# A change to a kernel

A Trainium2 kernel in raw Bass. Each change is traced through the code before it is run; then its result is given, and at the end why.

## The inputs

From the reference program:

~~~python
kernel_name = 'mk_decoder_preln_d2_seqx_r4_845cf4'
~~~

The reference program's inputs, by name, type and shape:

~~~text
x: float32 [8, 112, 512]
ctx_512: float32 [8, 375, 128]
L0_attn_Wq: float32 [512, 2048]
L0_attn_bq: float32 [2048]
L0_attn_Wk: float32 [512, 512]
L0_attn_bk: float32 [512]
L0_attn_Wv: float32 [512, 512]
L0_attn_bv: float32 [512]
L0_attn_Wo: float32 [2048, 512]
L0_attn_bo: float32 [512]
L0_attn_sinks: float32 [32]
L0_xattn_Wq: float32 [2048, 512]
L0_xattn_w_kc_q: float32 [16, 128, 384]
L0_xattn_w_kc_kv: float32 [16, 128, 128]
L0_xattn_W_qr: float32 [16, 384, 64]
L0_xattn_W_kr: float32 [16, 128, 64]
L0_xattn_Wo: float32 [512, 2048]
L0_ffn_w_fc: float32 [2048, 512]
L0_ffn_w_proj: float32 [512, 2048]
L1_attn_Wq: float32 [2048, 512]
L1_attn_Wk: float32 [512, 512]
L1_attn_Wv: float32 [512, 512]
L1_attn_Wo: float32 [512, 2048]
L1_xattn_Wq: float32 [512, 512]
L1_xattn_Wkv_expand: float32 [1024, 128]
L1_xattn_Wout: float32 [512, 512]
L1_ffn_Wg: float32 [2, 512, 8]
L1_ffn_bg: float32 [2, 8]
L1_ffn_Wup: float32 [6, 512, 256]
L1_ffn_bup: float32 [6, 256]
L1_ffn_Wsw: float32 [6, 256, 256]
L1_ffn_bsw: float32 [6, 256]
L1_ffn_Wdn: float32 [6, 256, 512]
L1_ffn_bdn: float32 [6, 512]
L1_ffn_Wsu: float32 [512, 512]
L1_ffn_bsu: float32 [512]
L1_ffn_Wsa: float32 [256, 256]
L1_ffn_bsa: float32 [256]
L1_ffn_Wsd: float32 [512, 512]
L1_ffn_bsd: float32 [512]
~~~

## The kernel

This version passes the check below. Parts that the changes do not touch are left out, as marked.

~~~python
from contextlib import ExitStack
from itertools import islice
import numpy as np
import concourse.bass as bass
from concourse import mybir
F = mybir.dt.float32
R = mybir.dt.float32r
A = mybir.AluOpType
ACT = mybir.ActivationFunctionType
AX = mybir.AxisListType
NB, S, D, L = 8, 112, 512, 375
LP = 384
# ... lines 13 to 54 left out
def build(nc, g):
# ... lines 56 to 63 left out
    with ExitStack() as ctx:
# ... lines 65 to 866 left out
                                last.then_inc(*done("pe_q", "k", hp, half, e_))
                    if hp == 7 and half == 0:
                        e.wait_ge(*upon("act_q", "C", 7))
                        x_scores(e, 0)
        def act_q(e):
            for st in range(2, 10):
                if st < 8:
                    key_hi(e, st)
                    key_query_out(e, st)
                if st == 9:
                    e.activation(expo[:, :], C("ones")[:, 0:1], ACT.Exp)
                if st > 1:
                    hp = st - 2
                    for half in range(2):
                        if hp:
                            e.wait_ge(*upon("pe_q", "k", hp - 1, half, 1))
                        e.wait_ge(*upon("pe_q", "q", hp, half))
                        e.activation(qrh[half][:, 0, :], PS[:, 3 + half, 0:HT], ACT.Copy).then_inc(*done("act_q", "qr", hp, half))
                if st <= 8:
                    token_query_hi(e, st - 1)
                if st > 1:
                    hp = st - 2
                    for half in range(2):
                        h = 2 * hp + 1
                        e.wait_ge(*upon("pe_q", "k", hp, half, 1))
                        e.activation(qx_at(half, h), psv(kbank(half, 1, hp)), ACT.Copy).then_inc(*done("act_q", "o", hp, half))
        def dve_q(e):
            for st in range(2, 10):
                if st < 8:
                    key_lo(e, st)
                if st > 1:
                    hp = st - 2
                    for half in range(2):
                        e.wait_ge(*upon("act_q", "qr", hp, half))
                        e.tensor_tensor(qrh[half][:, 1, :], PS[:, 3 + half, 0:HT], qrh[half][:, 0, :].bitcast(F),
                                        A.subtract).then_inc(*done("dve_q", "qr", hp, half))
                if st <= 8:
                    token_query_lo(e, st - 1)
                if st > 1:
                    hp = st - 2
                    for half in range(2):
                        if hp == 7 and half:
                            x_largest(e, 0)
                        h = 2 * hp
                        e.wait_ge(*upon("pe_q", "k", hp, half, 0))
                        e.tensor_copy(qx_at(half, h), psv(kbank(half, 0, hp))).then_inc(*done("dve_q", "o", hp, half))
                for b in range(NB)[st - 2 + (st > 4):st - 1 + (st > 3)]:
                    rotate_columns(e, b)
        def pool_q(e):
            e.wait_ge(*upon("sp_ct", 1))
            e.wait_ge(*upon("sp_ck", 1))
            for b in range(NB):
                rotate_rows(e, b)
            for i in range(2):
                e.tensor_scalar(kxh[i][:, L:L + 1], C("ones")[:, 0:1], 0.0, None, A.mult)
                last = e.tensor_scalar(kxl[i][:, L:L + 1], C("ones")[:, 0:1], 0.0, None, A.mult)
            last.then_inc(*done("pool_x", "pad"))
            keys_parts(e, 0)
            query_parts(e, 0, 0)
        UX = 64
        def keys_parts(e, b):
            e.wait_ge(*upon("dve_ctx", "k", b if b == 0 else NB - 1))
            if b > 1:
                e.wait_ge(*upon("pe_x", "sc", 8 * b - 9))
            e.tensor_copy(kxh[b % 2][:, 0:L], kvT[:, b, :]).then_inc(*done("pool_x", "kh", b))
            e.wait_ge(*upon("pool_x", "kh", b))
            e.tensor_tensor(kxl[b % 2][:, 0:L], kvT[:, b, :], kxh[b % 2][:, 0:L].bitcast(F), A.subtract).then_inc(*done("pool_x", "k", b))
        def tiles(u):
            return range(2 * (u % 4), min(2 * (u % 4) + 2, 7))
        def slot_of(s):
            return QO[:, 8 * (s % 2) + s // 2, :, :].rearrange("p h s -> p (h s)")
        def query_parts(e, s, i):
            q = slot_of(s)[:, (0, 512)[i]:(512, 896)[i]]
            if s < 2 or s == 8:
                hp, half = (2 + i, 0) if s == 0 else (6 + i, 0) if s == 1 else (7, 1)
                e.wait_ge(*upon("dve_q", "o", hp, half))
                e.wait_ge(*upon("act_q", "o", hp, half))
            if s:
                e.wait_ge(*upon("pe_x", "sc", 4 * s - 3 + 2 * i))
            e.tensor_copy(qxh[i][:, :], q).then_inc(*done("pool_x", "qh", s, i))
# ... lines 947 to 958 stand in the diff
                    e.wait_ge(*upon("dve_x", "rx", u))
                    x_share(e, u).then_inc(*done("pool_x", "p", u))
                if st == 6:
                    rest_w(e, piece["ox", 0][0])
            for i in range(1, 3):
                rest_w(e, piece["ox", i][0])
        def x_share(e, u):
            k, n = u % 4, len(tiles(u))
            return e.tensor_tensor(Sx[k][:, 0:n, 0:L], Sx[k][:, 0:n, 0:L], rx[:, k, 0:n].unsqueeze(2).to_broadcast([P, n, L]), A.mult)
        def x_scores(e, u):
            b, bank, i = u // 8, 2 * (u % 2), u % 4 // 2
            if u % 8 == 0:
                e.wait_ge(*upon("pool_x", "k", b))
            e.wait_ge(*upon("pool_x", "q", u // 4, i))
            if u > 1:
                e.wait_ge(*upon("act_x", "exp", u - 2))
            for t in tiles(u):
                o = t % 4 * 128
                last = mm3(e, PS[:, bank + t % 2, 0:L + 1], qxh[i][:, o:o + 128], qxl[i][:, o:o + 128], kxh[b % 2][:, :],
                           kxl[b % 2][:, :], True, True)
            last.then_inc(*done("pe_x", "sc", u))
        def x_largest(e, u):
            bank, n = 2 * (u % 2), len(tiles(u))
            e.wait_ge(*upon("pe_x", "sc", u))
            e.tensor_reduce(nm[:, u % 4, 0:n], PS[:, bank:bank + n, 0:L], AX.X, A.max, negate=True).then_inc(*done("dve_x", "nm", u))
        def x_values(e, s, j0, j1):
            b = s // 2
            if j0 == 0:
                e.wait_ge(*upon("dve_x", "t", 4 * s + 3))
                e.wait_ge(*upon(f"sp_v4{b % 2}", b, 3))
                if s:
                    e.wait_ge(*upon("act_x", "o", s - 1))
                else:
                    for half in range(2):
                        e.wait_ge(*upon("dve_q", "o", 7, half))
                        e.wait_ge(*upon("act_q", "o", 7, half))
            for j in range(j0, j1):
                for r in range(4):
                    p = slice(32 * r, 32 * r + 32)
                    last = e.matmul(PS[:, 4 + r, 0:224], V4[b % 2][p, j, :], TX[s % 2][p, :, 32 * j:32 * j + 32], start=j == 0,
                                    stop=j == LP // 32 - 1)
            if j1 == LP // 32:
                last.then_inc(*done("pe_x", "pv", s))
        def pe_x(e):
            for st in range(UX + 4):
                s, k = st // 4, st % 4
                if 0 < st < UX:
                    x_scores(e, st)
                if s > 1 and k < 2:
                    x_values(e, s - 2, 4 + 4 * k, 8 + 4 * k)
                if 0 < s <= UX // 4 and k == 3:
                    x_values(e, s - 1, 0, 4 if s < UX // 4 else 12)
                if st == UX:
                    e.wait_ge(*upon("act_x", "exp", UX - 2))
                    value_of(e, 0)
            e.wait_ge(*upon("act_x", "exp", UX - 1))
            value_of(e, 1)
            e.wait_ge(*upon("act_mag", 15))
            e.matmul(PS[:, 2, 0:16], C("ones"), gam[:, :, 8:16], start=True, stop=True).then_inc(*done("pe_thr"))
        def act_x(e):
            def out(s):
                e.wait_ge(*upon("pe_x", "pv", s))
                e.activation(slot_of(s).rearrange("p (t r q) -> p r t q", t=7, r=4),
                             PS[:, 4:8, 0:224].rearrange("p r (t q) -> p r t q", t=7), ACT.Copy).then_inc(*done("act_x", "o", s))
            for st in range(UX + 3):
                s, k = st // 4, st % 4
                if k == 2 and s > 1:
                    out(s - 2)
                if st < UX:
                    bank = 2 * (st % 2)
                    if st > 3:
                        e.wait_ge(*upon("dve_x", "t", st - 4))
                    e.wait_ge(*upon("dve_x", "nm", st))
                    for i in range(len(tiles(st))):
                        last = e.activation(Sx[k][:, i, 0:L], PS[:, bank + i, 0:L], ACT.Exp, bias=nm[:, k, i:i + 1], scale=1.0,
                                            accum_out=sx[:, k, i:i + 1])
# ... lines 1035 to 1049 stand in the diff
            value_hi(e, 1)
            for c in range(4):
                ox_hi(e, c, 1)
        def dve_x(e):
            for st in range(UX + 2):
                if 0 < st < UX:
                    x_largest(e, st)
                if 0 <= st - 1 < UX:
                    u = st - 1
                    k, n = u % 4, len(tiles(u))
                    e.wait_ge(*upon("act_x", "exp", u))
                    e.reciprocal(rx[:, k, 0:n], sx[:, k, 0:n]).then_inc(*done("dve_x", "rx", u))
                if st == 1:
                    e.wait_ge(*upon("pool_ctx", "k", NB - 1))
                    e.wait_ge(*upon("pe_q", "k", 7, 1, 1))
                    for i in range(4):
                        e.memset(Sx[i][:, :, L:LP], 0.0).then_inc(*done("dve_x", "pad", i))
                if st > 1:
                    u = st - 2
                    s = u // 4
                    if u % 4 == 0 and s > 1:
                        e.wait_ge(*upon("pe_x", "pv", s - 2))
                    if u % 4 == 3:
                        e.wait_ge(*upon("dve_x", "rx", u))
                        x_share(e, u).then_inc(*done("dve_x", "p", u))
                        e.wait_ge(*upon("dve_x", "p", u))
                    else:
                        e.wait_ge(*upon("pool_x", "p", u))
                    if u < 4:
                        e.wait_ge(*upon("dve_x", "pad", u))
                    for i, t in enumerate(tiles(u)):
                        last = e.transpose(TX[s % 2][:, t, :], Sx[u % 4][:, i, :])
                    last.then_inc(*done("dve_x", "t", u))
                if st in (56, 58, 60, 62):
                    ox_lo(e, (st - 56) // 2, 0)
            value_lo(e, 0)
            value_lo(e, 1)
            threshold(e)
            for c in range(4):
                ox_lo(e, c, 1)
        OX = 16
        first_ox = piece["ox", 0][0]
        def ox_batches(c, part):
            return (0, NB) if c > 3 else (6 * part, 6 + 2 * part)
        def ox_src(c, part):
            b0, b1 = ox_batches(c, part)
            return QO[:, 8 * (c // 8) + b0:8 * (c // 8) + b1, c % 8, :]
        def ox_part(hl, c, part):
            b0, b1 = ox_batches(c, part)
            return XT[:, hl, c % 4, :].rearrange("p (b s) -> p b s", b=NB)[:, b0:b1, :]
        def ox_hi(e, c, part=1):
            e.wait_ge(*upon("act_x", "o", 2 * ox_batches(c, part)[1] - 1))
            if c > 3:
                e.wait_ge(*upon("pe_ox", "c", c - 4))
            elif part == 0:
                e.wait_ge(*upon("act_mag", 15))
            e.activation(ox_part(0, c, part), ox_src(c, part), ACT.Copy).then_inc(*done("act_ox", "hi", c, part))
        def ox_lo(e, c, part=1):
            e.wait_ge(*upon("act_ox", "hi", c, part))
            e.tensor_tensor(ox_part(1, c, part), ox_src(c, part), ox_part(0, c, part).bitcast(F),
                            A.subtract).then_inc(*done("dve_ox", "lo", c, part))
        def value_bank(j):
            return PS[:, j if j < 2 else 7, :]
        def value_of(e, j):
            k = first_ox + j
            w = has_w(e, k)
            if j == 2:
                e.wait_ge(*upon("act_x", "o", UX // 4 - 1))
            elif j > 2:
                e.wait_ge(*upon("dve_ox", "v", j - 1))
            mm3(e, value_bank(j), w[:, 0, 0:128], w[:, 1, 0:128], w[:, 0, 128:640], w[:, 1, 128:640], True,
                True).then_inc(*done("pe_ox", "v", j))
            freed[k] = "pe_ox", "v", j
        def value_hi(e, j):
            e.wait_ge(*upon("pe_ox", "v", j))
            e.wait_ge(*(upon("pe_ox", "c", j - 4) if j > 3 else upon("dve_x", "t", UX - 1) if j < 3 else
                        upon("pe_x", "pv", UX // 4 - 1)))
            e.activation(VX[j % 4][:, 0, :], value_bank(j), ACT.Copy).then_inc(*done("act_ox", "v", j))
        def value_lo(e, j):
            e.wait_ge(*upon("act_ox", "v", j))
# ... lines 1130 to 1209 left out
        def pe_ox(e):
# ... lines 1211 to 1214 left out
            for c in range(OX - 4):
                e.wait_ge(*upon("dve_ox", "lo", c, 1 if c else 0))
                e.wait_ge(*upon("dve_ox", "v", c))
                for t in range(NT):
# ... lines 1219 to 1224 left out
                    if c == 0 and t == 4:
                        e.wait_ge(*upon("act_x", "o", UX // 4 - 1))
# ... lines 1227 to 1245 left out
        def act_ox(e):
            round_w(e, first_ox + 3)
            for c in range(OX):
                if c < OX - 3:
                    round_w(e, first_ox + c + 4)
                for j in values_at(c):
                    value_hi(e, j)
# ... lines 1253 to 2298 left out
                        add(G, [t])
                        if G == 7 and t:
                            lo(t - 1)
        def pool_moe(e):
            def next_w(k):
                if k + 3 < len(order):
                    rest_w(e, k + 3)
            for G in range(16):
                next_w(up_piece(G))
                if G % 8 == 0:
                    e.wait_ge(*upon("dve_g", "eq", G // 8))
                next_w(sw_piece(G))
                if G % 8 == 1:
                    e.wait_ge(*upon("act_g", "first", G // 8))
                    e.tensor_tensor(gw3[:, :, 8:16], gw[:, :, :], gw3[:, :, 0:8].bitcast(F), A.subtract).then_inc(*done("pool_g", "rest", G // 8))
                if G % 8:
                    next_w(dn_piece(G - 1))
                if G == 1:
                    for t in range(NT):
                        e.wait_ge(*upon("dve_ln", "lne", t, "xn"))
                        e.tensor_tensor(x[:, t, :], x[:, t, :], RES[:, t, :], A.add).then_inc(*done("pool_m", "x", t))
                if G % 8 == 7:
                    next_w(dn_piece(G))
        def sync(e):
            flat = g["x"].rearrange("b s d -> (b s) d")
            def rows(t):
                e.dma_start(x[:, t, :], flat[t * P:(t + 1) * P, :]).then_inc(*landed(f"sp_x{t}"))
            def magnitude(q):
                m = "wpj" if q > 7 else "wfc"
                e.wait_ge(*(upon("act_mag", q - 4) if q > 3 else upon("pe_q", "q", 7, 1)))
                e.dma_start(wsum[q % 4][:, :], g[m][:, q % 8 * 1024:q % 8 * 1024 + 1024]).then_inc(*landed(f"sp_ws{q % 4}", q))
            def weights(m, j):
                out = raw[m][0][:, 2 * j:2 * j + 2, :] if m == 0 or j < 7 else raw[m][1][:, :, :]
                src = g["wpj" if m else "wfc"][:, j * 1024:j * 1024 + 1024].rearrange("p (k n) -> p k n", k=2)
                e.dma_start(out, src).then_inc(*landed(f"sp_raw{m}{j}"))
            rows(0)
            e.dma_start(cst[:, 0:P], g["cst"][:, 0:P]).then_inc(*landed("sp_ident"))
            rows(1)
            load(e, 0)
            load(e, 1)
            rows(2)
            rows(3)
            load(e, 2)
            rows(4)
            e.dma_start(bv[:, :], g["bob"][:, 1, :]).then_inc(*landed("sp_bv"))
            rows(5)
            rows(6)
            load(e, 3)
            e.dma_start(cst[:, P:], g["cst"][:, P:]).then_inc(*landed("sp_cst"))
            e.dma_start(sml[:, :], g["sml"]).then_inc(*landed("sp_sml"))
            load(e, 4)
            e.dma_start(bo[0:S, :], g["bob"][:, 0, :]).then_inc(*landed("sp_bob", "first"))
            e.dma_start(bo[S:P, :], g["bob"][0:P - S, 0, :]).then_inc(*landed("sp_bob"))
            for k in range(5, 18):
                load(e, k)
            o, n = SMALL["bg"]
            e.wait_ge(*upon("sp_sml"))
            b, m = SMALL["bdn"]
            for i in range(2):
                e.dma_start(sml[8 * i + 8:8 * i + 16, b:b + m], g["sml"][0:8, b:b + m]).then_inc(*landed("sp_again", i))
            e.dma_start(sml[S:P, o:o + n], g["sml"][0:P - S, o:o + n]).then_inc(*landed("sp_fix", 0))
            o, n = CONST["tri"]
            e.wait_ge(*upon("sp_cst"))
            e.dma_start(cst[S:P, o:o + n], g["cst"][0:P - S, o:o + n]).then_inc(*landed("sp_fix", 1))
            e.wait_ge(*upon("pe_a0", "pv", U0 - 1))
            e.dma_start(tabT[:, :, :], g["tabT"]).then_inc(*landed("sp_ct", 0))
            e.dma_start(tabK[:, :, :, :], g["tabK"]).then_inc(*landed("sp_ct", 1))
            e.dma_start(kvT[:, :, :], g["ctxT"]).then_inc(*landed("sp_ck", 0))
            e.dma_start(kvr[:, :, :, :], g["ctxK"]).then_inc(*landed("sp_ck", 1))
            for k in range(18, first_ox + 3):
                load(e, k)
            e.wait_ge(*upon("pool_ctx", "k", NB - 1))
            for c in range(3):
                e.dma_start(rotated[:, c * 125:c * 125 + 125, :].rearrange("b p d -> p b d"), kvr[:, c, :, :]).then_inc(*landed("sp_rot", c))
            e.dma_start(rotated[:, L:LP, :].rearrange("b p d -> p b d"), kvr[0:LP - L, 0, :, :]).then_inc(*landed("sp_rot", 3))
            e.wait_ge(*upon("sp_rot", 3))
            def replicate(b):
                if b > 1:
                    e.wait_ge(*upon("pe_x", "pv", 2 * b - 3))
                for r in range(4):
# ... lines 2379 to 2387 stand in the diff
                    replicate(q // 2)
            load(e, first_ox + 4)
            load(e, first_ox + 5)
            e.wait_ge(*upon("pe_x", "pv", UX // 4 - 1))
            for j in range(4):
                weights(0, j)
            load(e, first_ox + 6)
            for j in range(4, 8):
                weights(0, j)
                if j % 2:
                    load(e, first_ox + 5 + j // 2)
            weights(1, 7)
            load(e, first_ox + 9)
            e.wait_ge(*upon("dve_ox", "lo", 7, 1))
            for j in range(7):
                weights(1, j)
                if j % 2:
                    load(e, first_ox + 10 + j // 2)
            for k in range(first_ox + 13, first_ox + 18):
                load(e, k)
            kc = piece["o1", 6][0]
            for k in range(first_ox + 18, kc):
                load(e, k)
            e.wait_ge(*upon("pe_a1", "pv", U1 - 1))
            e.dma_start(kc_[:, :, :], g["ctxT"][:, :, 0:S]).then_inc(*landed("sp_kc"))
            for k in range(kc, len(order)):
                load(e, k)
            flat = g["out"].rearrange("b s d -> (b s) d")
            for t in range(NT):
                e.wait_ge(*upon("dve_m", "sum", 15, t))
                e.dma_start(flat[t * P:(t + 1) * P, :], x[:, t, :]).then_inc(*landed("sp_out", t))
            e.wait_ge(*upon("sp_out", NT - 1))
        def tensor(e):
            for stage in (pe_proj0, pe_att0, pe_o0, pe_q, pe_x, pe_ox, pe_ffn, pe_proj1, pe_att1, pe_o1, pe_q2, pe_att2, pe_o2,
                          pe_moe):
                stage(e)
        def scalar(e):
            for stage in (act_proj0, act_att0, act_o0, act_q, act_x, act_ox, act_ffn, act_proj1, act_att1, act_o1, act_q2,
                          act_att2, act_o2, act_moe):
                stage(e)
        def vector(e):
            for stage in (dve_proj0, dve_att0, dve_o0, dve_q, dve_x, dve_ox, dve_ffn, dve_proj1, dve_att1, dve_o1, dve_q2,
                          dve_att2, dve_o2, dve_moe):
                stage(e)
        def gpsimd(e):
            for stage in (pool_proj0, pool_att0, pool_o0, pool_q, pool_x, pool_ox, pool_ffn, pool_proj1, pool_att1, pool_o1, pool_q2, pool_att2,
                          pool_o2, pool_moe):
                stage(e)
        counting = Counting()
        for program in (tensor, scalar, vector, gpsimd, sync):
            program(counting)
        count.clear()
        live[0] = True
        block = ctx.enter_context(nc.Block())
        @block.sync
        def _(e):
            sync(e)
        @block.tensor
        def _(e):
            tensor(e)
        @block.scalar
        def _(e):
            scalar(e)
        @block.vector
        def _(e):
            vector(e)
        @block.gpsimd
        def _(e):
            gpsimd(e)
def tables():
    f = np.float32
    t = np.arange(L, dtype=f)
    c = np.zeros((128, NCONST), f)
    def put(name, a):
        o, n = CONST[name]
        c[0:a.shape[0], o:o + a.shape[1]] = a
    put("ident", np.eye(128, dtype=f))
    inv = f(1.0) / f(10000.0) ** (np.arange(0, 64, 2, dtype=f) / f(64))
    fr = t[:S, None] * inv[None, :]
    put("cos0", np.tile(np.cos(fr).T, (4, 1)).astype(f))
    put("sin0", np.tile(np.sin(fr).T, (4, 1)).astype(f))
    inv = f(1.0) / f(10000.0) ** (np.arange(0, 128, 2, dtype=f) / f(128))
    fr = t[:, None] * inv[None, :]
    cos, sin = np.repeat(np.cos(fr), 2, axis=1).astype(f), np.repeat(np.sin(fr), 2, axis=1).astype(f)
# ... lines 2472 to 2490 left out
    st = np.zeros((len(where), 128, PW), f)
# ... lines 2492 to 2579 left out
~~~

## The check

Each version is built for the chip and then run in the instruction-level simulator with its race detector on. The run must end, and the outputs must be finite and agree with the reference within bounds. A version can fail by a data race, a semaphore race, a deadlock, NaN or inf, wrong values, a read of memory that it has not written, or a refusal by the build. The simulator fills memory that was never written with NaN and refuses most reads of bytes that still belong to an earlier tile. The race detector takes semaphore waits and drains, with what follows from them, as order. Queue order serves between TensorE's matmuls and transposes, except in the row-tile case below; on another engine it does not order a compute instruction's write after an earlier compute instruction's read, whatever the distance. It also counts as data races, when nothing orders them, two engines on one PSUM bank and 32-partition quadrant, reads included; two matmuls from different row tiles of one tiling mode into one bank and quadrant; and two Pool instructions in which different Q7 cores both read or both write the same 16 partitions, the cores being counted from each operand's start partition. A wait on an engine's compute instruction covers its earlier compute instructions. Most reads of SBUF or PSUM bytes last written under another tensor's name are refused, padding included.

## Change 1, to the kernel above

~~~diff
--- before.py
+++ after.py
@@ -947,12 +947,13 @@
             e.wait_ge(*upon("pool_x", "qh", s, i))
             e.tensor_tensor(qxl[i][:, :], q, qxh[i][:, :].bitcast(F), A.subtract).then_inc(*done("pool_x", "q", s, i))
         def pool_x(e):
+            keys_parts(e, 1)
             for st in range(UX + 1):
                 if st % 4 == 0 and st < UX:
                     query_parts(e, st // 4, 1)
-                if st % 4 == 2 and st + 2 < UX:
+                if st % 4 == 1 and st + 3 < UX:
                     query_parts(e, st // 4 + 1, 0)
-                if st % 8 == 4 and st // 8 + 1 < NB:
+                if st and st % 8 == 0 and st // 8 + 1 < NB:
                     keys_parts(e, st // 8 + 1)
                 if st % 4:
                     u = st - 1
@@ -1035,15 +1036,14 @@
                     last.then_inc(*done("act_x", "exp", st))
                 if st == 4:
                     round_w(e, piece["ox", 0][0])
-                if st % 3 == 2 and 1 <= st // 3 <= 16:
-                    q = st // 3 - 1
+                if st % 3 == 2 and 2 <= st // 3 <= 17:
+                    q = st // 3 - 2
                     e.wait_ge(*upon(f"sp_ws{q % 4}", q))
                     e.activation(wsum[q % 4][:, :], wsum[q % 4][:, :], ACT.Abs,
                                  accum_out=gam[:, q // 8, 8 + q % 8:9 + q % 8]).then_inc(*done("act_mag", q))
                 if st in (55, 57, 59, 61):
                     ox_hi(e, (st - 55) // 2, 0)
-                if st == UX + 1:
-                    value_hi(e, 0)
+            value_hi(e, 0)
             round_w(e, piece["ox", 1][0])
             out(UX // 4 - 1)
             round_w(e, piece["ox", 2][0])
@@ -2379,9 +2379,10 @@
                     e.dma_start(V4[b % 2][32 * r:32 * r + 32, :, :],
                                 rotated[b, :, :].rearrange("(j c) d -> c j d", c=32)).then_inc(*landed(f"sp_v4{b % 2}", b, r))
             replicate(0)
-            replicate(1)
             for q in range(16):
                 magnitude(q)
+                if q == 1:
+                    replicate(1)
                 if q == 4:
                     load(e, first_ox + 3)
                 if q > 4 and q % 2 == 1 and q // 2 < NB:
~~~

### Trace

1. Hunks in order.
- `pool_x`: `keys_parts(e, 1)` moves to the top. `query_parts(s+1, 0)` moves from st%4==2 to st%4==1. `keys_parts(b)` for b≥2 moves from st=8b-12 to st=8b-8. Touches `kxh`, `kxl`, `qxh[0]`, `qxl[0]`, `kvT`, semaphore pool_x.
- `act_x`: the sixteen Abs passes over `wsum` move three stages later. `value_hi(e, 0)` moves from st=65 to after the loop. Touches `wsum`, `gam`, bank 0, `VX[0]`.
- `sync`: `replicate(1)` moves after `magnitude(1)`. Touches `V4[1]`, sp_v41, `wsum[0..1]`.

2. Trip counts. Queries: st=1 gives s=1, st=5 gives s=2, st=57 gives s=15 (60<64), st=61 gives 64<64, false. With `query_parts(e, 0, 0)` in `pool_q`, s=0..15 are all covered. Keys: b=0 in `pool_q`, b=1 at the top, st=8 gives b=2, st=48 gives b=7, st=56 gives 8<8, false. Magnitudes: st=8 gives q=0, st=29 gives q=7, st=53 gives q=15, and 56 gives st//3=18, excluded. Nothing is dropped or doubled.

3. Is `qxh[0]` overwritten too early? Its readers have u%4 in 0,1, so the last reader of s-1 is u=4s-3. The guard is `upon("pe_x", "sc", 4 * s - 3 + 2 * i)`, exactly that. For s=1 it is sc 1, for s=15 it is sc 57. The source slot for s=1 is still guarded by `upon("dve_q", "o", hp, half)` and its act_q partner at (6,0). For s=2 at st=5, the q(1,1) call at st=4 has already waited for (7,0).

4. Can the earlier wait on sc 4m+1, at Pool st=4m+1, deadlock? Pool has then finished shares up to u=4m-2; u=4m-1 is DVE's. `x_scores(4m+1)` waits for exp 4m-1, which waits for t 4m-5 and nm 4m-1. DVE reaches `x_largest(4m-1)` after transposing u=4m-4, which needs p 4m-4, already done. On PE the preceding `x_values` start, at PE st=4m-1, is for s=m-2 and needs t 4m-5. No link needs p 4m. For m=0, sc 1 needs only q(0,0), and k 0 was needed by sc 0; both are in `pool_q`. The cycle does not exist.

5. Keys for b≥2: `kxh[b % 2]` was last read by u=8(b-2)+7=8b-9, and the wait is on sc 8b-9. At st=8 that is sc 7, already waited by `query_parts(2, 1)`. The consumer is x_scores(8b), that is u=16 for b=2 and u=56 for b=7. Shares that Pool withholds at st=8b-8 start at u=8b-8, and sc 8b-9 needs exp 8b-11, hence t 8b-15. Free of a cycle.

6. Does reading `kvT` later, b=7 at st=48 instead of 44, expose it to an overwriter? The nearest early writer in this stage is `ox_hi` at Act st=55, into `XT`, whose placement is not printed. Even if they shared bytes, Act has by then done exp 55, which waited for t 51; t 51 waited for its DVE share after t 50, which waited for p 50, which Pool issues after keys 7. Pool p 50 completing covers the earlier Pool instructions. Order holds.

7. `keys_parts(e, 1)` at the top: it waits for `upon("dve_ctx", "k", b if b == 0 else NB - 1)`, dve_ctx k 7. In `dve_q` the slices are st=2: 0, 3: 1, 4: 2 and 3, 5: 4, 6: 5, 7: 6, 8: 7, so k 7 comes at the end of st=8. Does that stage need anything Pool now withholds? `pe_q` calls `x_scores(e, 0)` at hp 7, needing k 0 and q(0,0), both earlier on Pool. `rotate_rows` for all eight b also precedes. Stage 8 of DVE and Act needs `pe_q` k results, not q(0,1). No deadlock in the printed lines.

8. Is `kxh[1]` or `kxl[1]` free at that earlier moment? Formerly Pool had passed sc 1 and rx 2, so all of `pe_q` was finished. Now only dve_ctx k 7 lies behind, and `pe_q` hp 7 may be running. The allocation is in left-out lines. Both buffers' column L is already written in `pool_q` by the loop `for i in range(2)`, before any such wait, and `kxh[0]`, `kxl[0]` are filled there. That indicates live buffers, though it does not prove columns 0:L free. `kxh[1]` has no earlier reader in x stages: its first is u=8, which waits for pool_x k 1. The RAW on `kxh` inside Pool keeps its kh wait.

9. Magnitude chain. Act at st=3q+8 waits for sp_ws q. SP issues it after act_mag q-4 and after replicate(b) for b≤(q-1)//2. For q=6, replicate(2) waits for pv 1, done at PE st=13, against Act st=26. For q=14, replicate(6) waits for pv 9, done at PE st=45, against Act st=50. Later Abs only adds slack here.
The opposite direction: replicate(b) at q=2b+1 needs act_mag 2b-3, at Act st=6b-1, while `x_values(2b)` starts at PE st=8b+7. For b=2: 11 against 23. For b=7: 41 against 63. Still ahead.
`wsum[q%4]` reuse stays guarded by `upon("act_mag", q - 4)`.

10. After q=15 at st=53, `ox_hi(e, 0, 0)` at st=55 waits for act_mag 15 and for o 11, from out(11) at st=54. Both are earlier on Act. `pe_x`'s wait for act_mag 15 before the bank 2 matmul also resolves.

11. `replicate(1)`: `magnitude(0)` and `(1)` wait only for pe_q q (7,1). Then four DMAs count on sp_v41 as before, with no sharing with sp_ws. The reader `x_values(2)` waits for `upon(f"sp_v4{b % 2}", b, 3)` at PE st=15. `rotated` was landed by sp_rot before replicate(0). Replicate(3), the next user of sp_v41, waits for pv 3, which is after the readers' full count.

12. `value_hi(e, 0)` now follows out(14) at st=66. out(14) needs pv 14, finished by PE at st=65, which follows `value_of(e, 0)` at st=64. `value_of(0)` waits for exp 62. `x_values(15)` needs t 63 and o 14; neither needs act_ox v 0. value_hi(0) waits for pe_ox v 0 and t 63, both reachable. Bank 0 has no further printed PE write before it. DVE's `value_lo(e, 0)` comes after its loop and waits for act_ox v 0. No cycle, and the waits guarding `VX[0]` travel inside the function.

13. Semaphore values: the reordered pool_x, act_mag and act_ox increments are numbered by the `Counting` run over the same program, so each `upon` follows its new position. No engine gains a new incrementer on a shared semaphore.

14. Forecast: a pass. The riskiest new access is Pool's write of `kxh[1][:, 0:L]` and `kxl[1]` while `pe_q` may still run. The data side is closed by the dve_ctx k 7 wait; the placement side rests on left-out allocation and is only supported by the earlier pad writes. If anything fails, a data race on those bytes would be met first.

Verdict before the run: it passes the check (chance of passing: 80 in 100).

### Result

The version passed the check.

## Why change 1 passed

A near version deadlocked:

~~~text
DeadlockException: Deadlock detected!
simulate(): machine quiescent with 37 timeline(s) still parked — deadlock:
  core 0 I-11612: parked on SemWait { wait: SyncWait { sync_type: semaphore, id: 133, ant_name: Some("act_mag"), wait_mode: sem_ge_imm, wait_value: Some(16), wait_reg: None }, receive_overhead_ns: 8 }
  core 0 I-14404: parked on SemWait { wait: SyncWait { sync_type: semaphore, id: 210, ant_name: Some("act_ox"), wait_mode: sem_ge_imm, wait_value: Some(1), wait_reg: None }, receive_overhead_ns: 7 }
[cut]
~~~

From that version to this one:

~~~diff
--- before.py
+++ after.py
@@ -1037,6 +1037,6 @@
                 if st == 4:
                     round_w(e, piece["ox", 0][0])
-                if st % 3 == 2 and 4 <= st // 3 <= 19:
-                    q = st // 3 - 4
+                if st % 3 == 2 and 2 <= st // 3 <= 17:
+                    q = st // 3 - 2
                     e.wait_ge(*upon(f"sp_ws{q % 4}", q))
                     e.activation(wsum[q % 4][:, :], wsum[q % 4][:, :], ACT.Abs,
@@ -2380,11 +2380,12 @@
                                 rotated[b, :, :].rearrange("(j c) d -> c j d", c=32)).then_inc(*landed(f"sp_v4{b % 2}", b, r))
             replicate(0)
-            replicate(1)
             for q in range(16):
                 magnitude(q)
+                if q == 1:
+                    replicate(1)
                 if q == 4:
                     load(e, first_ox + 3)
-                if q > 2 and q % 2 and q < 14:
-                    replicate(q // 2 + 1)
+                if q > 4 and q % 2 == 1 and q // 2 < NB:
+                    replicate(q // 2)
             load(e, first_ox + 4)
             load(e, first_ox + 5)
~~~

The tightest place is in `act_x`. `ox_hi(e, (st - 55) // 2, 0)` runs first at st=55. For c=0, part 0 it executes `e.wait_ge(*upon("act_mag", 15))`, which is sixteen increments. Those increments come from the same Act queue.

With `q = st // 3 - 2`, q runs at st=3q+8. q=15 is issued at st=53, two stages before the wait.

The near version had `4 <= st // 3 <= 19` and `q = st // 3 - 4`, so q runs at st=3q+14. q=13 is at st=53, q=14 at 56 and q=15 at 59. At st=55 Act has issued only fourteen increments and waits for sixteen, two of which stand behind it on its own queue.

The message fits. I-11612 is parked on act_mag with `wait_value: Some(16)`. I-14404 is parked on act_ox value 1, likely `ox_lo(e, 0, 0)` on Vector, waiting for the first `ox_hi`. The message names no engines, and PE also waits for act_mag 15 before its bank 2 matmul.

The deciding rule comes from the code: an in-order queue cannot pass a wait whose increments it issues later.

On a chip. No chip run of this version is shown, and a pass in the simulator leaves that open.

The trace in hindsight. The forecast was right. Step 10 decided it: q=15 at st=53, before the wait at st=55.

Step 1 is false: keys move "from st=8b-12 to st=8b-8". The old test `st % 8 == 4` gives 8b-4. Step 6 repeats it: "b=7 at st=48 instead of 44"; the old stage is 52, so the read of `kvT` moved earlier and the later-read worry had no basis. Step 8's "sc 1 and rx 2" understates: at the old st=4, `query_parts(e, 1, 1)` had already waited for sc 3.

Step 9's bound "replicate(b) for b≤(q-1)//2" is false for odd q from 5 on: `replicate(q // 2)` follows `magnitude(q)`, so the last one before it is b=q//2-1. Its examples, q=6 and q=14, are even and stand. Its "only adds slack" holds for Act's wait on sp_ws alone, as its "here" says; waits on act_mag lose slack, and the near run shows the limit.

Steps 7 and 8 leaned on left-out `rotate_columns`, `pe_q` and allocation lines. The pass settles their doubts for the simulator.

To carry over. When work that increments a semaphore is moved to later stages of a loop, compute the stage of its last increment and compare it with the first wait for the full count on the same engine's queue.
